# A change to a kernel

A Trainium2 kernel in raw Bass. Each change is traced through the code before it is run; then its result is given, and at the end why.

## The inputs

From the reference program:

~~~python
kernel_name = 'mk_adaln_d1_jaxref_r8_b8add2'
~~~

The reference program's inputs, by name, type and shape:

~~~text
L0_attn_x: float32 [8, 512, 128]
L0_attn_W_in: float32 [256, 128]
L0_attn_conv_w: float32 [128, 3]
L0_attn_W_x: float32 [96, 128]
L0_attn_W_dt: float32 [128, 64]
L0_attn_b_dt: float32 [128]
L0_attn_A_log: float32 [128, 16]
L0_attn_D_param: float32 [128]
L0_attn_W_C: float32 [128, 16]
L0_attn_W_out: float32 [128, 128]
L0_ffn_gate_w: float32 [2, 128]
L0_ffn_w1: float32 [2, 128, 512]
L0_ffn_b1: float32 [2, 512]
L0_ffn_w2: float32 [2, 512, 128]
L0_ffn_b2: float32 [2, 128]
L0_ffn_sw1: float32 [128, 512]
L0_ffn_sb1: float32 [512]
L0_ffn_sw2: float32 [512, 128]
L0_ffn_sb2: float32 [128]
L0_c: float32 [8, 128]
L0_wmod: float32 [128, 768]
~~~

## The kernel

This version passes the check below.

~~~python
from contextlib import ExitStack
import numpy as np
import concourse.bass as bass
from concourse import mybir
FP32 = mybir.dt.float32
ALU = mybir.AluOpType
ACT = mybir.ActivationFunctionType
BATCH, T, D = 8, 512, 128
STATES, RANK, HIDDEN, EXPERTS = 16, 64, 512, 2
NETS = EXPERTS + 1
HCH = HIDDEN // 128
TILES = NETS * HCH
PAIR = 2
GROUPS = STATES // PAIR
ADDS = GROUPS - 1
LN_EPS, DT_EPS, GATE_FLOOR = 1e-5, 1e-5, 0.25
A_RING = 3
BU_RING = 4
S_RING = 4
G_RING = 3
EARLY_TILES = 5
LATE_TILES = TILES - EARLY_TILES
POOL_GROUPS = (0, 3, 6)
DVE_GROUPS = tuple(g for g in range(GROUPS) if g not in POOL_GROUPS)
COLS = {}
_at = 0
for _name, _n in (("conv", 3), ("b_dt", 1), ("a_log", STATES), ("d", 1), ("b1", TILES), ("b2", NETS),
                  ("c", BATCH), ("gate", EXPERTS)):
    COLS[_name] = (_at, _at + _n)
    _at += _n
N_COLS = _at
CHUNKS = T // 128
AHEAD = 2
X_LOADS = [(0, 1), (1, 2), (2, 4), (4, 6), (6, 8)]
XN_BANKS = 3
PE_TAPS = 2
TAPS = 3
DT_RING = 2
def adaln_kernel(nc, x, xT, cols, conv_rows, wsq, wmod, wlow, w1, w2, ident, b_dram, outT):
    ctx = ExitStack()
    with ctx:
        def sb(name, shape, dt=FP32):
            return ctx.enter_context(nc.sbuf_tensor(name, shape, dt))
        def sem(name):
            return ctx.enter_context(nc.semaphore(name))
        cols_sb = sb("cols_sb", [128, N_COLS])
        wsq_sb = sb("wsq_sb", [128, 3 * D + STATES])
        wmod_sb = sb("wmod_sb", [128, 6 * D])
        wlow_sb = sb("wlow_sb", [RANK, 4 * D])
        w1_sb = sb("w1_sb", [128, NETS, HIDDEN])
        w2_sb = sb("w2_sb", [128, NETS, HCH, D])
        ident_sb = sb("ident_sb", [128, 128])
        conv_rep = sb("conv_rep", [128, TAPS, D])
        w_taps = sb("w_taps", [128, TAPS, D])
        cen = sb("cen", [128, 128])
        mean_mat = sb("mean_mat", [128, 128])
        gate_diff = sb("gate_diff", [128, 1])
        gate_rep = sb("gate_rep", [128, 128])
        m_dt = sb("m_dt", [128, D])
        m_c = sb("m_c", [128, D])
        a_pos = sb("a_pos", [128, STATES])
        a_neg = sb("a_neg", [128, STATES])
        b2_sum = sb("b2_sum", [128, 1])
        b2_gb = sb("b2_gb", [128, BATCH])
        c_silu = sb("c_silu", [128, BATCH])
        mod = sb("mod", [128, 6, BATCH])
        g_sign = sb("g_sign", [128, 2, BATCH])
        g_size = sb("g_size", [128, 2, BATCH])
        ones_col = sb("ones_col", [128, 1])
        eps_col = sb("eps_col", [128, 1])
        def col(name, i=0, n=1):
            return cols_sb[:, COLS[name][0] + i:COLS[name][0] + i + n]
        w_xc, w_z, w_out = (wsq_sb[:, k * D:(k + 1) * D] for k in range(3))
        w_b = wsq_sb[:, 3 * D:3 * D + STATES]
        x_res = sb("x_res", [128, BATCH * T])
        xs_all = sb("xs_all", [128, BATCH * T])
        zs_all = sb("zs_all", [128, BATCH * T])
        conv_all, h1_all = xs_all, zs_all
        a_stats = sb("a_stats", [128, BATCH * CHUNKS, 6])
        a_mean = sb("a_mean", [128, BATCH * CHUNKS])
        a_diff = sb("a_diff", [128, BATCH * CHUNKS])
        a_var = sb("a_var", [128, BATCH * CHUNKS])
        a_rstd = sb("a_rstd", [128, BATCH * CHUNKS])
        half_neg = sb("half_neg", [128, BATCH * CHUNKS])
        dt_ring = sb("dt_ring", [128, DT_RING, T])
        dt_log = sb("dt_log", [128, T])
        u_two = sb("u_two", [128, 2, T])
        b_sb = sb("b_sb", [STATES, T])
        b_rep = sb("b_rep", [128, GROUPS, PAIR, T])
        bu_ring = sb("bu_ring", [128, BU_RING, PAIR, T])
        s_ring = sb("s_ring", [128, S_RING, PAIR, T])
        x_tok = s_ring[:].rearrange("p r s t -> p (r s t)").rearrange("p (b c d) -> p b c d", b=BATCH, c=CHUNKS)
        s_acc = sb("s_acc", [128, PAIR, T])
        s_sum = sb("s_sum", [128, T])
        y_sb = sb("y_sb", [128, T])
        x2_two = sb("x2_two", [128, 2, T])
        sq2 = sb("sq2", [128, T])
        rstd_sb = sb("rstd_sb", [128, T])
        x2_norm = sb("x2_norm", [128, T])
        h2 = sb("h2", [128, NETS, T])
        g_ring = sb("g_ring", [128, G_RING, T])
        net_sb = sb("net_sb", [128, T])
        out_sb = sb("out_sb", [128, T])
        bank = ctx.enter_context(nc.psum_tensor("bank", [128, 8, 512], FP32))
        prep = bank[:, 3, :]
        u_ps, b_bank = bank[:, 3, :], bank[0:STATES, 5, :]
        net_out, misc = bank[:, 6, :], bank[:, 7, :]
        ld_cols, ld_wsq, ld_wmod, ld_wlow = sem("ld_cols"), sem("ld_wsq"), sem("ld_wmod"), sem("ld_wlow")
        ld_w1, ld_w2, ld_ident, ld_xT = sem("ld_w1"), sem("ld_w2"), sem("ld_ident"), sem("ld_xT")
        ld_conv, taps_set = sem("ld_conv"), sem("taps_set")
        ld_x = [sem(f"ld_x_{n}") for n in range(len(X_LOADS))]
        cen_set, consts_set, gate_sub, gate_set = sem("cen_set"), sem("consts_set"), sem("gate_sub"), sem("gate_set")
        cond_done, mod_mm, mod_step, mod_done = sem("cond_done"), sem("mod_mm"), sem("mod_step"), sem("mod_done")
        low_mm, low_done, a_exp_done, a_ready = sem("low_mm"), sem("low_done"), sem("a_exp_done"), sem("a_ready")
        stats_done, moments_done, rstd_done = sem("stats_done"), sem("moments_done"), sem("rstd_done")
        xn_done, xnt_mm, h1_done, xc_mm, z_mm = sem("xn_done"), sem("xnt_mm"), sem("h1_done"), sem("xc_mm"), sem("z_mm")
        conv_mid, conv_done, zs_done, xs_done = sem("conv_mid"), sem("conv_done"), sem("zs_done"), sem("xs_done")
        b_mm, b_copied, b_stored, dt_mm = sem("b_mm"), sem("b_copied"), sem("b_stored"), sem("dt_mm")
        b_loaded = [sem(f"b_loaded_{g}") for g in range(GROUPS)]
        dt_abs, dt_relu, dt_exp, dt_ln, dt_done = (sem("dt_abs"), sem("dt_relu"), sem("dt_exp"), sem("dt_ln"),
                                                   sem("dt_done"))
        u_done, u_copied, decay_done, scan_done = sem("u_done"), sem("u_copied"), sem("decay_done"), sem("scan_done")
        bu_dve, bu_pool, added, sum_done = sem("bu_dve"), sem("bu_pool"), sem("added"), sem("sum_done")
        last_added = sem("last_added")
        c_mm, cs_done, y_done, o_mm = sem("c_mm"), sem("cs_done"), sem("y_done"), sem("o_mm")
        attn_done, x2_done, cen2_mm, sq2_done = sem("attn_done"), sem("x2_done"), sem("cen2_mm"), sem("sq2_done")
        var2_mm, ln2_done, rstd2_done = sem("var2_mm"), sem("ln2_done"), sem("rstd2_done")
        xn2_done, h2_done, gate_mm = sem("xn2_done"), sem("h2_done"), sem("gate_mm")
        first_done, second_done = sem("first_done"), sem("second_done")
        hid_mm, hid_done, net_mm, net_scaled = sem("hid_mm"), sem("hid_done"), sem("net_mm"), sem("net_scaled")
        out_done, stored = sem("out_done"), sem("stored")
        LAST = BATCH - 1
        def seq(tile, b):
            return tile[:, b * T:(b + 1) * T]
        def var_bank(j):
            return bank[:, 4 if j < LAST else 0, :]
        def hidden_bank(n):
            return bank[:, 4 + n % 2, :]
        def wait_bu(eng, i, g):
            if g in POOL_GROUPS:
                eng.wait_ge(bu_pool, len(POOL_GROUPS) * i + POOL_GROUPS.index(g) + 1)
            else:
                eng.wait_ge(bu_dve, len(DVE_GROUPS) * i + DVE_GROUPS.index(g) + 1)
        def wait_bu_slot(eng, i, g):
            before = GROUPS * i + g - BU_RING
            if before >= 0:
                eng.wait_ge(scan_done, PAIR * before + PAIR)
        block = ctx.enter_context(nc.Block())
        @block.sync
        def _(sp):
            x_v = x.rearrange("b (c p) d -> p b c d", p=128)
            def load_x(n):
                first, end = X_LOADS[n]
                sp.dma_start(x_tok[:, first:end], x_v[:, first:end]).then_inc(ld_x[n], 16)
            def store_b(p):
                sp.wait_ge(b_copied, p + 1)
                sp.dma_start(b_dram[p], b_sb[:]).then_inc(b_stored, 16)
            def spread_b(p, g):
                if g == 0:
                    sp.wait_ge(b_stored, 16 * (p + 1))
                if p > 0:
                    wait_bu(sp, p - 1, g)
                rows = b_dram[p, PAIR * g:PAIR * g + PAIR, :].partition_broadcast(128)
                sp.dma_start(b_rep[:, g], rows).then_inc(b_loaded[g], 16)
            def store_out(f):
                sp.wait_ge(out_done, f + 1)
                sp.dma_start(outT[:, f * T:(f + 1) * T], out_sb[:]).then_inc(stored, 16)
            load_x(0)
            sp.dma_start(ident_sb[:], ident).then_inc(ld_ident, 16)
            load_x(1)
            sp.dma_start(wsq_sb[:], wsq).then_inc(ld_wsq, 16)
            sp.dma_start(conv_rep[:], conv_rows.partition_broadcast(128)).then_inc(ld_conv, 16)
            load_x(2)
            sp.dma_start(wlow_sb[:], wlow).then_inc(ld_wlow, 16)
            load_x(3)
            load_x(4)
            sp.dma_start(w1_sb[:], w1).then_inc(ld_w1, 16)
            sp.dma_start(w2_sb[:], w2).then_inc(ld_w2, 16)
            sp.dma_start(x_res[:], xT).then_inc(ld_xT, 16)
            store_b(0)
            for g in range(GROUPS):
                spread_b(0, g)
            store_b(1)
            for i in range(BATCH + 2):
                for g in range(GROUPS):
                    if i + 1 < BATCH:
                        spread_b(i + 1, g)
                    if g == 4 and 0 <= i - 2:
                        store_out(i - 2)
                if i + 2 < BATCH:
                    store_b(i + 2)
            sp.wait_ge(stored, 16 * BATCH)
        @block.tensor
        def _(pe):
            def transposes(b):
                pe.wait_ge(xn_done, CHUNKS * (b + 1))
                if b >= XN_BANKS:
                    pe.wait_ge(h1_done, b - XN_BANKS + 1)
                for c in range(CHUNKS):
                    last = nc.tensor.transpose(bank[:, b % XN_BANKS, c * 128:(c + 1) * 128], x_tok[:, b, c], ident_sb[:])
                last.then_inc(xnt_mm, 1)
            def project(b):
                pe.wait_ge(h1_done, b + 1)
                out = bank[:, 4 + b % 2, :]
                if b - 2 >= PE_TAPS:
                    pe.wait_ge(conv_done, 2 * (b - 1 - PE_TAPS))
                elif b >= 2:
                    pe.wait_ge(xs_done, b - 1)
                if b >= PE_TAPS:
                    nc.tensor.matmul(out, w_xc, seq(h1_all, b), start=True, stop=True).then_inc(xc_mm, 1)
                else:
                    if b == 0:
                        pe.wait_ge(taps_set, 1)
                    h1 = seq(h1_all, b)
                    nc.tensor.matmul(out, w_taps[:, 1], h1, start=True, stop=False)
                    nc.tensor.matmul(out[:, 1:T], w_taps[:, 0], h1[:, 0:T - 1], start=False, stop=False)
                    nc.tensor.matmul(out[:, 0:T - 1], w_taps[:, 2], h1[:, 1:T], start=False, stop=True).then_inc(xc_mm, 1)
                if b >= 2:
                    pe.wait_ge(zs_done, b - 1)
                nc.tensor.matmul(bank[:, 6 + b % 2, :], w_z, seq(h1_all, b), start=True, stop=True).then_inc(z_mm, 1)
            pe.wait_ge(ld_wmod, 16)
            pe.wait_ge(cond_done, 1)
            for m in range(6):
                last = nc.tensor.matmul(prep[:, m * BATCH:(m + 1) * BATCH], wmod_sb[:, m * D:(m + 1) * D], c_silu[:],
                                        start=True, stop=True)
            last.then_inc(mod_mm, 1)
            pe.wait_ge(ld_ident, 16)
            for b in range(AHEAD):
                transposes(b)
            pe.wait_ge(ld_wlow, 16)
            nc.tensor.matmul(prep[:, D:2 * D], wlow_sb[:, 0:D], wlow_sb[:, D:2 * D], start=True, stop=True)
            nc.tensor.matmul(prep[:, 2 * D:3 * D], wlow_sb[:, 2 * D:3 * D], wlow_sb[:, 3 * D:4 * D],
                             start=True, stop=True).then_inc(low_mm, 1)
            pe.wait_ge(ld_wsq, 16)
            for b in range(BATCH):
                project(b)
                if b + AHEAD < BATCH:
                    transposes(b + AHEAD)
                if b == 1:
                    pe.wait_ge(mod_step, 1)
                    pe.wait_ge(low_done, 2)
                    pe.wait_ge(xs_done, 1)
                    nc.tensor.matmul(prep[0:STATES], w_b, seq(xs_all, 0), start=True, stop=True).then_inc(b_mm, 1)
                if b == 2:
                    pe.wait_ge(b_copied, 1)
                    nc.tensor.matmul(prep, m_dt[:], seq(xs_all, 0), start=True, stop=True).then_inc(dt_mm, 1)
            pe.wait_ge(ld_w1, 16)
            pe.wait_ge(ld_w2, 16)
            pe.wait_ge(gate_set, 1)
            pe.wait_ge(cen_set, 2)
            pe.wait_ge(conv_done, 2 * (BATCH - PE_TAPS))
            pe.wait_ge(xs_done, BATCH)
            pe.wait_ge(zs_done, BATCH)
            def b_projection(p, f):
                if f >= 0:
                    pe.wait_ge(hid_done, TILES * (f + 1))
                elif p > 1:
                    pe.wait_ge(b_copied, p)
                nc.tensor.matmul(b_bank, w_b, seq(xs_all, p), start=True, stop=True).then_inc(b_mm, 1)
            def dt_projection(p, j):
                if j >= 0:
                    pe.wait_ge(first_done, j + 1)
                elif p > 1:
                    pe.wait_ge(dt_done, p)
                nc.tensor.matmul(misc, m_dt[:], seq(xs_all, p), start=True, stop=True).then_inc(dt_mm, 1)
            def c_projection(j):
                pe.wait_ge(dt_done, min(j + 3, BATCH))
                if j >= 1:
                    pe.wait_ge(first_done, j)
                nc.tensor.matmul(misc, m_c[:], seq(xs_all, j), start=True, stop=True).then_inc(c_mm, 1)
            def out_projection(j):
                pe.wait_ge(y_done, j + 1)
                nc.tensor.matmul(misc, w_out, y_sb[:], start=True, stop=True).then_inc(o_mm, 1)
            def centre2(j):
                pe.wait_ge(x2_done, j + 1)
                nc.tensor.matmul(misc, cen[:], x2_two[:, j % 2], start=True, stop=True).then_inc(cen2_mm, 1)
            def variance2(j):
                pe.wait_ge(sq2_done, j + 1)
                if j == LAST:
                    pe.wait_ge(scan_done, STATES * BATCH)
                elif j > 0:
                    pe.wait_ge(hid_done, TILES * j - 1)
                nc.tensor.matmul(var_bank(j), mean_mat[:], sq2[:], start=True, stop=True).then_inc(var2_mm, 1)
            def gate(j):
                pe.wait_ge(h2_done, j + 1)
                pe.wait_ge(xn2_done, j + 1)
                nc.tensor.matmul(misc, gate_rep[:], h2[:, 0], start=True, stop=True).then_inc(gate_mm, 1)
            def hidden(b, t):
                n = TILES * b + t
                if t == 0:
                    pe.wait_ge(h2_done, b + 1)
                if t == HCH:
                    pe.wait_ge(first_done, b + 1)
                if t == 2 * HCH:
                    pe.wait_ge(second_done, b + 1)
                if n >= 2:
                    pe.wait_ge(hid_done, n - 1)
                if t == 1:
                    pe.wait_ge(b_copied, min(b + 4, BATCH))
                e, m = divmod(t, HCH)
                nc.tensor.matmul(hidden_bank(n), w1_sb[:, e, m * 128:(m + 1) * 128], h2[:, e],
                                 start=True, stop=True).then_inc(hid_mm, 1)
            def output(b, t):
                n = TILES * b + t
                if t == 0 and b > 0:
                    pe.wait_ge(net_scaled, b)
                pe.wait_ge(hid_done, n + 1)
                e, m = divmod(t, HCH)
                nc.tensor.matmul(net_out, w2_sb[:, e, m], g_ring[:, n % G_RING],
                                 start=(t == 0), stop=(t == TILES - 1)).then_inc(net_mm, 1)
            def expert_tile(b, t):
                hidden(b, t)
                if t:
                    output(b, t - 1)
                if t == TILES - 1:
                    output(b, t)
            def last_steps():
                j, f = LAST, LAST - 1
                expert_tile(f, EARLY_TILES)
                expert_tile(f, EARLY_TILES + 1)
                out_projection(j)
                expert_tile(f, EARLY_TILES + 2)
                centre2(j)
                expert_tile(f, EARLY_TILES + 3)
                variance2(j)
                for t in range(EARLY_TILES + 4, TILES - 1):
                    expert_tile(f, t)
                gate(j)
                expert_tile(f, TILES - 1)
                for t in range(TILES):
                    expert_tile(j, t)
            for i in range(BATCH):
                j, f = i - 1, i - 2
                mix, rest = 0 <= j < BATCH, 0 <= f
                for s in range(STATES):
                    if i == 0 and s == 1:
                        b_projection(1, f)
                        dt_projection(1, j)
                    if mix and s == 2:
                        c_projection(j)
                    if mix and s == 5:
                        out_projection(j)
                    if mix and s == 7:
                        centre2(j)
                    if mix and s == 8:
                        variance2(j)
                    if i + 2 < BATCH and s == 8:
                        b_projection(i + 2, f)
                    if rest and s < LATE_TILES:
                        expert_tile(f, EARLY_TILES + s)
                    if mix and s == 11:
                        gate(j)
                    if mix and s >= STATES - EARLY_TILES:
                        expert_tile(j, s - (STATES - EARLY_TILES))
                    if i + 2 < BATCH and s == 13:
                        dt_projection(i + 2, j)
                    if i == LAST and s == 14:
                        c_projection(LAST)
            last_steps()
        @block.scalar
        def _(act):
            act.dma_start(cols_sb[:], cols).then_inc(ld_cols, 16)
            act.dma_start(wmod_sb[:], wmod).then_inc(ld_wmod, 16)
            act.wait_ge(ld_cols, 16)
            nc.scalar.activation(c_silu[:], col("c", 0, BATCH), ACT.Silu).then_inc(cond_done, 1)
            def modulate(b):
                act.wait_ge(xnt_mm, b + 1)
                nc.scalar.activation(seq(h1_all, b), bank[:, b % XN_BANKS, :], ACT.Identity, bias=mod[:, 0, b:b + 1],
                                     scale=mod[:, 1, b:b + 1]).then_inc(h1_done, 1)
            def middle_tap(b):
                act.wait_ge(xc_mm, b + 1)
                nc.scalar.activation(seq(conv_all, b), bank[:, 4 + b % 2, :], ACT.Copy,
                                     scale=col("conv", 1)).then_inc(conv_mid, 1)
            def silu_z(b):
                act.wait_ge(z_mm, b + 1)
                nc.scalar.activation(seq(zs_all, b), bank[:, 6 + b % 2, :], ACT.Silu).then_inc(zs_done, 1)
            def silu_conv(b):
                act.wait_ge(conv_done, 2 * (b - PE_TAPS) + 2)
                nc.scalar.activation(seq(xs_all, b), seq(conv_all, b), ACT.Silu).then_inc(xs_done, 1)
            def silu_xc(b):
                act.wait_ge(xc_mm, b + 1)
                nc.scalar.activation(seq(xs_all, b), bank[:, 4 + b % 2, :], ACT.Silu).then_inc(xs_done, 1)
            def copy_b(p, projected):
                act.wait_ge(b_mm, p + 1)
                if p > 0:
                    act.wait_ge(b_stored, 16 * p)
                nc.scalar.activation(b_sb[:], projected, ACT.Copy).then_inc(b_copied, 1)
            def dt_absolute(p, projected):
                act.wait_ge(dt_mm, p + 1)
                if p > 0:
                    act.wait_ge(dt_done, p)
                nc.scalar.activation(dt_log[:], projected, ACT.Abs, bias=col("b_dt")).then_inc(dt_abs, 1)
            def dt_exponential(p):
                act.wait_ge(dt_abs, p + 1)
                nc.scalar.activation(dt_log[:], dt_log[:], ACT.Exp, scale=-1.0).then_inc(dt_exp, 1)
            def dt_positive(p, projected):
                act.wait_ge(dt_abs, p + 1)
                nc.scalar.activation(projected, projected, ACT.Relu, bias=col("b_dt")).then_inc(dt_relu, 1)
            def dt_logarithm(p):
                act.wait_ge(dt_exp, p + 1)
                nc.scalar.activation(dt_log[:], dt_log[:], ACT.Ln, bias=ones_col[:]).then_inc(dt_ln, 1)
            def copy_u(p):
                act.wait_ge(u_done, p + 1)
                if p > 0:
                    act.wait_ge(bu_dve, len(DVE_GROUPS) * p)
                nc.scalar.activation(u_ps, u_two[:, p % 2], ACT.Copy).then_inc(u_copied, 1)
            def decay(q):
                i, n = divmod(q, STATES)
                if n == 0:
                    act.wait_ge(dt_done, i + 1)
                if q >= A_RING:
                    act.wait_ge(scan_done, q - A_RING + 1)
                nc.scalar.activation(bank[:, q % A_RING, :], dt_ring[:, i % DT_RING], ACT.Exp,
                                     scale=a_neg[:, n:n + 1]).then_inc(decay_done, 1)
            act.wait_ge(mod_done, 1)
            for b in range(AHEAD):
                modulate(b)
            for b in range(BATCH):
                if b > PE_TAPS:
                    silu_conv(b - 1)
                if b < PE_TAPS:
                    silu_xc(b)
                else:
                    middle_tap(b)
                silu_z(b)
                if b + AHEAD < BATCH:
                    modulate(b + AHEAD)
                if b == 2:
                    copy_b(0, prep[0:STATES])
                if b == 3:
                    dt_absolute(0, prep)
                    dt_positive(0, prep)
                    act.wait_ge(consts_set, 3)
                    nc.scalar.preload_act_table_set("natural_log_exp_and_others")
                    dt_exponential(0)
                    nc.scalar.activation(a_pos[:], col("a_log", 0, STATES), ACT.Exp).then_inc(a_exp_done, 1)
                    dt_logarithm(0)
                    act.wait_ge(a_exp_done, 1)
                    nc.scalar.activation(a_neg[:], a_pos[:], ACT.Copy, scale=-1.0).then_inc(a_ready, 1)
                if b == 6:
                    copy_u(0)
            silu_conv(BATCH - 1)
            nc.scalar.preload_act_table_set("natural_log_exp_and_others")
            act.wait_ge(a_ready, 1)
            decay(0)
            decay(1)
            def square2(j):
                act.wait_ge(cen2_mm, j + 1)
                nc.scalar.activation(sq2[:], misc, ACT.Square).then_inc(sq2_done, 1)
            def rstd2(j):
                act.wait_ge(var2_mm, j + 1)
                nc.scalar.activation(var_bank(j), var_bank(j), ACT.Ln, bias=eps_col[:]).then_inc(ln2_done, 1)
                act.wait_ge(ln2_done, j + 1)
                if j > 0:
                    act.wait_ge(xn2_done, j)
                nc.scalar.activation(rstd_sb[:], var_bank(j), ACT.Exp, scale=-0.5).then_inc(rstd2_done, 1)
            def modulate2(j):
                act.wait_ge(xn2_done, j + 1)
                if j > 0:
                    act.wait_ge(hid_mm, TILES * (j - 1) + HCH)
                    act.wait_ge(first_done, j)
                    act.wait_ge(second_done, j)
                nc.scalar.activation(h2[:, 0], x2_norm[:], ACT.Identity, bias=mod[:, 3, j:j + 1],
                                     scale=mod[:, 4, j:j + 1]).then_inc(h2_done, 1)
            def relu(b, t):
                n = TILES * b + t
                act.wait_ge(hid_mm, n + 1)
                if n >= G_RING:
                    act.wait_ge(net_mm, n - G_RING + 1)
                nc.scalar.activation(g_ring[:, n % G_RING], hidden_bank(n), ACT.Relu,
                                     bias=col("b1", t)).then_inc(hid_done, 1)
            def scale_net(f):
                act.wait_ge(net_mm, TILES * f + TILES)
                if f > 0:
                    act.wait_ge(out_done, f)
                nc.scalar.activation(net_sb[:], net_out, ACT.Identity, bias=b2_gb[:, f:f + 1],
                                     scale=mod[:, 5, f:f + 1]).then_inc(net_scaled, 1)
            def last_steps():
                j, f = LAST, LAST - 1
                for t in range(EARLY_TILES, EARLY_TILES + 3):
                    relu(f, t)
                square2(j)
                relu(f, EARLY_TILES + 3)
                rstd2(j)
                for t in range(EARLY_TILES + 4, TILES - 1):
                    relu(f, t)
                modulate2(j)
                relu(f, TILES - 1)
                scale_net(f)
                for t in range(TILES):
                    relu(j, t)
                scale_net(j)
            for i in range(BATCH):
                j, f = i - 1, i - 2
                mix, rest = 0 <= j < BATCH, 0 <= f
                for s in range(STATES):
                    q = STATES * i + s + A_RING - 1
                    if q < STATES * BATCH:
                        decay(q)
                    if i == 0 and s == 2:
                        copy_b(1, b_bank)
                    if i == 0 and s == 3:
                        dt_absolute(1, misc)
                        dt_exponential(1)
                        dt_positive(1, misc)
                        dt_logarithm(1)
                    if rest and s < LATE_TILES:
                        relu(f, EARLY_TILES + s)
                    if mix and s == 7:
                        square2(j)
                    if rest and s == 7:
                        scale_net(f)
                    if mix and s == 9:
                        rstd2(j)
                    if mix and s == 10:
                        modulate2(j)
                    if mix and s >= STATES - EARLY_TILES:
                        relu(j, s - (STATES - EARLY_TILES))
                    if i + 2 < BATCH and s == 10:
                        copy_b(i + 2, b_bank)
                    if i + 1 < BATCH and s == 12:
                        copy_u(i + 1)
                    if i + 2 < BATCH and s == 14:
                        dt_absolute(i + 2, misc)
                    if i + 2 < BATCH and s == 15:
                        dt_exponential(i + 2)
                        dt_positive(i + 2, misc)
                    if 1 <= i and i + 1 < BATCH and s == 0:
                        dt_logarithm(i + 1)
            last_steps()
        @block.vector
        def _(dve):
            nc.vector.memset(ones_col[:], 1.0).then_inc(consts_set, 1)
            nc.vector.memset(eps_col[:], LN_EPS).then_inc(consts_set, 1)
            nc.vector.memset(mean_mat[:], 1.0 / D).then_inc(cen_set, 1)
            nc.vector.memset(half_neg[:], -0.5).then_inc(consts_set, 1)
            dve.wait_ge(ld_ident, 16)
            nc.vector.tensor_scalar(cen[:], ident_sb[:], 1.0 / D, None, ALU.subtract).then_inc(cen_set, 1)
            def statistics(n):
                first, end = X_LOADS[n]
                dve.wait_ge(ld_x[n], 16)
                for b in range(first, end):
                    for c in range(CHUNKS):
                        last = nc.vector.bn_stats(a_stats[:, CHUNKS * b + c], x_tok[:, b, c])
                last.then_inc(stats_done, 1)
                g = slice(CHUNKS * first, CHUNKS * end)
                even, odd = a_stats[:, g, 0:3], a_stats[:, g, 3:6]
                dve.wait_ge(stats_done, n + 1)
                nc.vector.tensor_tensor(a_mean[:, g], even[:, :, 1], odd[:, :, 1], ALU.add)
                nc.vector.tensor_tensor(a_diff[:, g], even[:, :, 1], odd[:, :, 1], ALU.subtract)
                nc.vector.scalar_tensor_tensor(a_var[:, g], even[:, :, 2], D * LN_EPS, odd[:, :, 2],
                                               ALU.add, ALU.add).then_inc(moments_done, 1)
                dve.wait_ge(moments_done, 3 * n + 1)
                nc.vector.tensor_scalar(a_mean[:, g], a_mean[:, g], 0.5, None, ALU.mult)
                nc.vector.scalar_tensor_tensor(a_diff[:, g], a_diff[:, g], 0.25, a_diff[:, g],
                                               ALU.mult, ALU.mult).then_inc(moments_done, 1)
                dve.wait_ge(moments_done, 3 * n + 2)
                nc.vector.scalar_tensor_tensor(a_var[:, g], a_var[:, g], 1.0 / D, a_diff[:, g],
                                               ALU.mult, ALU.add).then_inc(moments_done, 1)
            def normalise(b):
                for n, (first, end) in enumerate(X_LOADS):
                    if first <= b < end:
                        dve.wait_ge(rstd_done, n + 1)
                for c in range(CHUNKS):
                    at = CHUNKS * b + c
                    nc.vector.tensor_scalar(x_tok[:, b, c], x_tok[:, b, c], a_mean[:, at:at + 1],
                                            a_rstd[:, at:at + 1], ALU.subtract, ALU.mult).then_inc(xn_done, 1)
            def convolve(b):
                xc, out = bank[:, 4 + b % 2, :], seq(conv_all, b)
                dve.wait_ge(conv_mid, b - PE_TAPS + 1)
                nc.vector.scalar_tensor_tensor(out[:, 1:T], xc[:, 0:T - 1], col("conv", 0), out[:, 1:T],
                                               ALU.mult, ALU.add).then_inc(conv_done, 1)
                dve.wait_ge(conv_done, 2 * (b - PE_TAPS) + 1)
                nc.vector.scalar_tensor_tensor(out[:, 0:T - 1], xc[:, 1:T], col("conv", 2), out[:, 0:T - 1],
                                               ALU.mult, ALU.add).then_inc(conv_done, 1)
            def modulation():
                dve.wait_ge(mod_mm, 1)
                dve.wait_ge(ld_cols, 16)
                mps = prep[:, 0:6 * BATCH].rearrange("p (m b) -> p m b", b=BATCH)
                nc.vector.tensor_copy(mod[:], mps).then_inc(mod_step, 1)
                nc.vector.tensor_tensor(b2_sum[:], col("b2", 0), col("b2", 1), ALU.add).then_inc(mod_step, 1)
                dve.wait_ge(mod_step, 2)
                gates, scales = mod[:, 2:6:3], mod[:, 1:5:3]
                nc.vector.tensor_scalar(scales, scales, 1.0, None, ALU.add).then_inc(mod_step, 1)
                nc.vector.tensor_scalar(g_sign[:], gates, 0.0, 2.0, ALU.is_ge, ALU.mult).then_inc(mod_step, 1)
                nc.vector.tensor_scalar(g_size[:], gates, -1.0, GATE_FLOOR, ALU.mult, ALU.max).then_inc(mod_step, 1)
                nc.vector.tensor_tensor(b2_sum[:], b2_sum[:], col("b2", 2), ALU.add).then_inc(mod_step, 1)
                dve.wait_ge(mod_step, 6)
                nc.vector.tensor_tensor(g_size[:], gates, g_size[:], ALU.max).then_inc(mod_step, 1)
                dve.wait_ge(mod_step, 7)
                nc.vector.scalar_tensor_tensor(gates, g_sign[:], -1.0, g_size[:], ALU.add, ALU.mult).then_inc(mod_step, 1)
                dve.wait_ge(mod_step, 8)
                nc.vector.tensor_scalar(b2_gb[:], mod[:, 5], b2_sum[:], None, ALU.mult).then_inc(mod_done, 1)
            def low_products():
                dve.wait_ge(low_mm, 1)
                nc.vector.tensor_copy(m_dt[:], prep[:, D:2 * D]).then_inc(low_done, 1)
                nc.vector.tensor_copy(m_c[:], prep[:, 2 * D:3 * D]).then_inc(low_done, 1)
                nc.vector.tensor_tensor(gate_diff[:], col("gate", 0), col("gate", 1), ALU.subtract).then_inc(gate_sub, 1)
                dve.wait_ge(gate_sub, 1)
                nc.vector.tensor_copy(gate_rep[:], gate_diff[:].to_broadcast([128, 128])).then_inc(gate_set, 1)
            def dt_sum(p, projected):
                dve.wait_ge(dt_ln, p + 1)
                dve.wait_ge(dt_relu, p + 1)
                if p >= DT_RING:
                    dve.wait_ge(decay_done, STATES * (p - DT_RING + 1))
                    dve.wait_ge(u_done, p - DT_RING + 1)
                nc.vector.scalar_tensor_tensor(dt_ring[:, p % DT_RING], dt_log[:], DT_EPS, projected,
                                               ALU.add, ALU.add).then_inc(dt_done, 1)
            statistics(0)
            modulation()
            statistics(1)
            normalise(0)
            statistics(2)
            normalise(1)
            low_products()
            normalise(2)
            normalise(3)
            statistics(3)
            normalise(4)
            normalise(5)
            statistics(4)
            normalise(6)
            for b in range(PE_TAPS, BATCH):
                convolve(b)
                if b == PE_TAPS:
                    normalise(7)
                    dt_sum(0, prep)
            def multiply(i, g):
                dve.wait_ge(u_copied, i + 1)
                dve.wait_ge(b_loaded[g], 16 * (i + 1))
                wait_bu_slot(dve, i, g)
                nc.vector.tensor_tensor(bu_ring[:, (GROUPS * i + g) % BU_RING], b_rep[:, g],
                                        u_ps.unsqueeze(1).to_broadcast([128, PAIR, T]), ALU.mult).then_inc(bu_dve, 1)
            def scan(i, n):
                q, g = STATES * i + n, n // PAIR
                group = GROUPS * i + g
                if n % PAIR == 0:
                    wait_bu(dve, i, g)
                    if group >= S_RING:
                        b, k = divmod(group - S_RING, GROUPS)
                        dve.wait_ge(added, ADDS * b + max(k, 1))
                dve.wait_ge(decay_done, q + 1)
                nc.vector.tensor_tensor_scan(s_ring[:, group % S_RING, n % PAIR], bank[:, q % A_RING, :],
                                             bu_ring[:, group % BU_RING, n % PAIR], 0.0,
                                             ALU.mult, ALU.add).then_inc(scan_done, 1)
            def last_sum():
                i, g = LAST, GROUPS - 1
                dve.wait_ge(scan_done, STATES * BATCH)
                dve.wait_ge(added, ADDS * i + g - 1)
                nc.vector.tensor_tensor(s_acc[:], s_acc[:], s_ring[:, (GROUPS * i + g) % S_RING],
                                        ALU.add).then_inc(last_added, 1)
                dve.wait_ge(last_added, 1)
                nc.vector.tensor_tensor(s_sum[:], s_acc[:, 0], s_acc[:, 1], ALU.add).then_inc(sum_done, 1)
            def combine(j):
                dve.wait_ge(c_mm, j + 1)
                dve.wait_ge(sum_done, j + 1)
                nc.vector.tensor_tensor(misc, misc, s_sum[:], ALU.mult).then_inc(cs_done, 1)
                dve.wait_ge(cs_done, j + 1)
                nc.vector.scalar_tensor_tensor(y_sb[:], seq(xs_all, j), col("d"), misc,
                                               ALU.mult, ALU.add).then_inc(y_done, 1)
            def residual1(j):
                dve.wait_ge(o_mm, j + 1)
                nc.vector.scalar_tensor_tensor(misc, misc, mod[:, 2, j:j + 1], seq(zs_all, j),
                                               ALU.mult, ALU.mult).then_inc(attn_done, 1)
                dve.wait_ge(attn_done, j + 1)
                if j >= 2:
                    dve.wait_ge(out_done, j - 1)
                if j == 0:
                    dve.wait_ge(ld_xT, 16)
                nc.vector.tensor_tensor(x2_two[:, j % 2], misc, seq(x_res, j), ALU.add).then_inc(x2_done, 1)
            def normalise2(j):
                dve.wait_ge(rstd2_done, j + 1)
                if j > 0:
                    dve.wait_ge(h2_done, j)
                nc.vector.tensor_tensor(x2_norm[:], misc, rstd_sb[:], ALU.mult).then_inc(xn2_done, 1)
            def mask_first(j):
                dve.wait_ge(gate_mm, j + 1)
                dve.wait_ge(h2_done, j + 1)
                if j > 0:
                    dve.wait_ge(hid_mm, TILES * (j - 1) + 2 * HCH)
                    dve.wait_ge(second_done, j)
                nc.vector.scalar_tensor_tensor(h2[:, 1], misc, 0.0, h2[:, 0], ALU.is_ge, ALU.mult).then_inc(first_done, 1)
            def last_second():
                dve.wait_ge(first_done, BATCH)
                dve.wait_ge(hid_mm, TILES * LAST)
                nc.vector.tensor_tensor(h2[:, 2], h2[:, 0], h2[:, 1], ALU.subtract).then_inc(second_done, 1)
            def last_residual():
                dve.wait_ge(net_scaled, BATCH)
                dve.wait_ge(stored, 16 * LAST)
                nc.vector.tensor_tensor(out_sb[:], net_sb[:], x2_two[:, LAST % 2], ALU.add).then_inc(out_done, 1)
            for i in range(BATCH + 2):
                j, f = i - 1, i - 2
                mix, scanning = 0 <= j < BATCH, i < BATCH
                for s in range(STATES):
                    if scanning and s == 0:
                        multiply(i, 1)
                    if scanning and s == 2:
                        multiply(i, 2)
                    if scanning and s == 5:
                        multiply(i, 4)
                    if scanning and s == 8:
                        multiply(i, 5)
                    if scanning and s == 10:
                        multiply(i, 7)
                    if scanning:
                        scan(i, s)
                    if i + 1 < BATCH and s == (5 if i == 0 else 2):
                        dt_sum(i + 1, misc)
                    if i == BATCH and s == 0:
                        last_sum()
                    if mix and s == 4:
                        combine(j)
                    if mix and s == 6:
                        residual1(j)
                    if mix and s == 10:
                        normalise2(j)
                    if mix and s == 12:
                        mask_first(j)
                        if j == LAST:
                            last_second()
            last_residual()
        @block.gpsimd
        def _(pool):
            def first_rstd(n):
                first, end = X_LOADS[n]
                g = slice(CHUNKS * first, CHUNKS * end)
                pool.wait_ge(moments_done, 3 * n + 3)
                nc.gpsimd.tensor_tensor(a_rstd[:, g], a_var[:, g], half_neg[:, g], ALU.pow).then_inc(rstd_done, 1)
            def multiply(i, g):
                pool.wait_ge(u_done, i + 1)
                pool.wait_ge(b_loaded[g], 16 * (i + 1))
                wait_bu_slot(pool, i, g)
                nc.gpsimd.tensor_tensor(bu_ring[:, (GROUPS * i + g) % BU_RING], b_rep[:, g],
                                        u_two[:, i % 2].unsqueeze(1).to_broadcast([128, PAIR, T]),
                                        ALU.mult).then_inc(bu_pool, 1)
            def make_u(p):
                pool.wait_ge(dt_done, p + 1)
                if p >= 2:
                    pool.wait_ge(u_copied, p - 1)
                    pool.wait_ge(bu_pool, len(POOL_GROUPS) * (p - 1))
                nc.gpsimd.tensor_tensor(u_two[:, p % 2], dt_ring[:, p % DT_RING], seq(xs_all, p), ALU.mult).then_inc(u_done, 1)
            def add(i, g):
                pool.wait_ge(scan_done, STATES * i + PAIR * g + PAIR)
                if g == 1:
                    if i > 0:
                        pool.wait_ge(sum_done, i)
                    first = s_ring[:, (GROUPS * i) % S_RING]
                else:
                    pool.wait_ge(added, ADDS * i + g - 1)
                    first = s_acc[:]
                nc.gpsimd.tensor_tensor(s_acc[:], first, s_ring[:, (GROUPS * i + g) % S_RING], ALU.add).then_inc(added, 1)
            def sum_pair(i):
                pool.wait_ge(added, ADDS * i + ADDS)
                if i > 0:
                    pool.wait_ge(cs_done, i)
                nc.gpsimd.tensor_tensor(s_sum[:], s_acc[:, 0], s_acc[:, 1], ALU.add).then_inc(sum_done, 1)
            def residual2(f):
                pool.wait_ge(net_scaled, f + 1)
                if f > 0:
                    pool.wait_ge(stored, 16 * f)
                nc.gpsimd.tensor_tensor(out_sb[:], net_sb[:], x2_two[:, f % 2], ALU.add).then_inc(out_done, 1)
            def mask_second(j):
                pool.wait_ge(first_done, j + 1)
                if j > 0:
                    pool.wait_ge(hid_mm, TILES * j)
                nc.gpsimd.tensor_tensor(h2[:, 2], h2[:, 0], h2[:, 1], ALU.subtract).then_inc(second_done, 1)
            pool.wait_ge(consts_set, 3)
            for n in range(len(X_LOADS)):
                first_rstd(n)
                if n == 0:
                    pool.wait_ge(ld_conv, 16)
                    pool.wait_ge(ld_wsq, 16)
                    nc.gpsimd.tensor_tensor(w_taps[:], conv_rep[:], w_xc.unsqueeze(1).to_broadcast([128, TAPS, D]),
                                            ALU.mult).then_inc(taps_set, 1)
            pool.wait_ge(xs_done, 1)
            make_u(0)
            multiply(0, 0)
            for i in range(BATCH + 1):
                j, f = i - 1, i - 2
                scanning = i < BATCH
                for s in range(STATES):
                    if s == 0 and scanning and i > 0:
                        add(i - 1, GROUPS - 1)
                        sum_pair(i - 1)
                    if scanning and s == 1:
                        multiply(i, 3)
                    if s == (9 if i == 0 else 3) and i + 1 < BATCH:
                        make_u(i + 1)
                    if scanning and s in (4, 6, 8, 10, 12, 14):
                        add(i, s // 2 - 1)
                    if scanning and s == 7:
                        multiply(i, 6)
                    if 0 <= f < LAST and s == 9:
                        residual2(f)
                    if i + 1 < BATCH and s == 11:
                        multiply(i + 1, 0)
                    if 0 <= j < LAST and s == 14:
                        mask_second(j)
def kernel(**inputs):
    import concourse.bacc as bacc
    from concourse.bass_utils import run_bass_kernel_spmd
    g = {k: np.asarray(v) for k, v in inputs.items()}
    def put(a):
        return np.ascontiguousarray(a)
    x = g["L0_attn_x"]
    w_x = g["L0_attn_W_x"]
    w_c_pad = np.zeros((RANK, 2 * D), np.float32)
    w_c_pad[:STATES, :D] = w_x[RANK + STATES:]
    w_c_pad[:STATES, D:] = g["L0_attn_W_C"].T
    w1 = np.stack([g["L0_ffn_sw1"], *g["L0_ffn_w1"]], 1)
    w2 = np.stack([g["L0_ffn_sw2"], *g["L0_ffn_w2"]], 0)
    b1 = np.stack([g["L0_ffn_sb1"], *g["L0_ffn_b1"]], 0)
    b2 = np.stack([g["L0_ffn_sb2"], *g["L0_ffn_b2"]], 0)
    arrays = {
        "x": x,
        "xT": x.reshape(BATCH * T, D).T,
        "cols": np.concatenate([g["L0_attn_conv_w"], g["L0_attn_b_dt"][:, None], g["L0_attn_A_log"],
                                g["L0_attn_D_param"][:, None], b1.reshape(TILES, 128).T, b2.T, g["L0_c"].T,
                                g["L0_ffn_gate_w"].T], 1),
        "conv_rows": g["L0_attn_conv_w"].T,
        "wsq": np.concatenate([g["L0_attn_W_in"].T, g["L0_attn_W_out"].T, w_x[RANK:RANK + STATES].T], 1),
        "wmod": g["L0_wmod"],
        "wlow": np.concatenate([w_x[:RANK], g["L0_attn_W_dt"].T, w_c_pad], 1),
        "w1": w1,
        "w2": w2.reshape(NETS, HCH, 128, D).transpose(2, 0, 1, 3),
        "ident": np.eye(128, dtype=np.float32),
    }
    nc = bacc.Bacc("TRN2", target_bir_lowering=False, num_devices=1)
    arrays = {f"in_{k}": put(v) for k, v in arrays.items()}
    aps = [nc.dram_tensor(k, v.shape, mybir.dt.from_np(v.dtype), kind="ExternalInput").ap() for k, v in arrays.items()]
    b_dram = nc.dram_tensor("b_dram", (BATCH, STATES, T), FP32).ap()
    outT = nc.dram_tensor("outT", (D, BATCH * T), FP32, kind="ExternalOutput").ap()
    adaln_kernel(nc, *aps, b_dram, outT)
    r = run_bass_kernel_spmd(nc, [arrays], core_ids=[0])
    return put(r.results[0]["outT"].reshape(D, BATCH, T).transpose(1, 2, 0))
~~~

## The check

Each version is built for the chip and then run in the instruction-level simulator with its race detector on. The run must end, and the outputs must be finite and agree with the reference within bounds. A version can fail by a data race, a semaphore race, a deadlock, NaN or inf, wrong values, a read of memory that it has not written, or a refusal by the build. The simulator fills memory that was never written with NaN and refuses most reads of bytes that still belong to an earlier tile.

## Change 1, to the kernel above

~~~diff
--- before.py
+++ after.py
@@ -99,8 +99,7 @@
         x2_norm = sb("x2_norm", [128, T])
         h2 = sb("h2", [128, NETS, T])
         g_ring = sb("g_ring", [128, G_RING, T])
-        net_sb = sb("net_sb", [128, T])
-        out_sb = sb("out_sb", [128, T])
+        net_two = sb("net_two", [128, 2, T])
         bank = ctx.enter_context(nc.psum_tensor("bank", [128, 8, 512], FP32))
         prep = bank[:, 3, :]
         u_ps, b_bank = bank[:, 3, :], bank[0:STATES, 5, :]
@@ -128,7 +127,8 @@
         xn2_done, h2_done, gate_mm = sem("xn2_done"), sem("h2_done"), sem("gate_mm")
         first_done, second_done = sem("first_done"), sem("second_done")
         hid_mm, hid_done, net_mm, net_scaled = sem("hid_mm"), sem("hid_done"), sem("net_mm"), sem("net_scaled")
-        out_done, stored = sem("out_done"), sem("stored")
+        x2_stored = [sem(f"x2_stored_{n}") for n in range(2)]
+        stored = [sem(f"stored_{n}") for n in range(2)]
         LAST = BATCH - 1
         def seq(tile, b):
             return tile[:, b * T:(b + 1) * T]
@@ -162,9 +162,9 @@
                     wait_bu(sp, p - 1, g)
                 rows = b_dram[p, PAIR * g:PAIR * g + PAIR, :].partition_broadcast(128)
                 sp.dma_start(b_rep[:, g], rows).then_inc(b_loaded[g], 16)
-            def store_out(f):
-                sp.wait_ge(out_done, f + 1)
-                sp.dma_start(outT[:, f * T:(f + 1) * T], out_sb[:]).then_inc(stored, 16)
+            def store_x2(j):
+                sp.wait_ge(x2_done, j + 1)
+                sp.dma_start(outT[:, j * T:(j + 1) * T], x2_two[:, j % 2]).then_inc(x2_stored[j % 2], 16)
             load_x(0)
             sp.dma_start(ident_sb[:], ident).then_inc(ld_ident, 16)
             load_x(1)
@@ -185,11 +185,13 @@
                 for g in range(GROUPS):
                     if i + 1 < BATCH:
                         spread_b(i + 1, g)
-                    if g == 4 and 0 <= i - 2:
-                        store_out(i - 2)
+                    if g == 4 and 0 <= i - 1 < BATCH:
+                        store_x2(i - 1)
                 if i + 2 < BATCH:
                     store_b(i + 2)
-            sp.wait_ge(stored, 16 * BATCH)
+            for n in range(2):
+                sp.wait_ge(x2_stored[n], 16 * BATCH // 2)
+                sp.wait_ge(stored[n], 16 * BATCH // 2)
         @block.tensor
         def _(pe):
             def transposes(b):
@@ -471,9 +473,9 @@
                                      bias=col("b1", t)).then_inc(hid_done, 1)
             def scale_net(f):
                 act.wait_ge(net_mm, TILES * f + TILES)
-                if f > 0:
-                    act.wait_ge(out_done, f)
-                nc.scalar.activation(net_sb[:], net_out, ACT.Identity, bias=b2_gb[:, f:f + 1],
+                if f >= 2:
+                    act.wait_ge(stored[f % 2], 16 * (f // 2))
+                nc.scalar.activation(net_two[:, f % 2], net_out, ACT.Identity, bias=b2_gb[:, f:f + 1],
                                      scale=mod[:, 5, f:f + 1]).then_inc(net_scaled, 1)
             def last_steps():
                 j, f = LAST, LAST - 1
@@ -664,7 +666,7 @@
                                                ALU.mult, ALU.mult).then_inc(attn_done, 1)
                 dve.wait_ge(attn_done, j + 1)
                 if j >= 2:
-                    dve.wait_ge(out_done, j - 1)
+                    dve.wait_ge(x2_stored[j % 2], 16 * (j // 2))
                 if j == 0:
                     dve.wait_ge(ld_xT, 16)
                 nc.vector.tensor_tensor(x2_two[:, j % 2], misc, seq(x_res, j), ALU.add).then_inc(x2_done, 1)
@@ -684,10 +686,6 @@
                 dve.wait_ge(first_done, BATCH)
                 dve.wait_ge(hid_mm, TILES * LAST)
                 nc.vector.tensor_tensor(h2[:, 2], h2[:, 0], h2[:, 1], ALU.subtract).then_inc(second_done, 1)
-            def last_residual():
-                dve.wait_ge(net_scaled, BATCH)
-                dve.wait_ge(stored, 16 * LAST)
-                nc.vector.tensor_tensor(out_sb[:], net_sb[:], x2_two[:, LAST % 2], ALU.add).then_inc(out_done, 1)
             for i in range(BATCH + 2):
                 j, f = i - 1, i - 2
                 mix, scanning = 0 <= j < BATCH, i < BATCH
@@ -718,7 +716,6 @@
                         mask_first(j)
                         if j == LAST:
                             last_second()
-            last_residual()
         @block.gpsimd
         def _(pool):
             def first_rstd(n):
@@ -756,9 +753,9 @@
                 nc.gpsimd.tensor_tensor(s_sum[:], s_acc[:, 0], s_acc[:, 1], ALU.add).then_inc(sum_done, 1)
             def residual2(f):
                 pool.wait_ge(net_scaled, f + 1)
-                if f > 0:
-                    pool.wait_ge(stored, 16 * f)
-                nc.gpsimd.tensor_tensor(out_sb[:], net_sb[:], x2_two[:, f % 2], ALU.add).then_inc(out_done, 1)
+                pool.wait_ge(x2_stored[f % 2], 16 * (f // 2 + 1))
+                pool.dma_start(outT[:, f * T:(f + 1) * T], net_two[:, f % 2], accum_op=ALU.add).then_inc(
+                    stored[f % 2], 16)
             def mask_second(j):
                 pool.wait_ge(first_done, j + 1)
                 if j > 0:
@@ -790,12 +787,13 @@
                         add(i, s // 2 - 1)
                     if scanning and s == 7:
                         multiply(i, 6)
-                    if 0 <= f < LAST and s == 9:
+                    if 0 <= f and s == 9:
                         residual2(f)
                     if i + 1 < BATCH and s == 11:
                         multiply(i + 1, 0)
                     if 0 <= j < LAST and s == 14:
                         mask_second(j)
+            residual2(LAST)
 def kernel(**inputs):
     import concourse.bacc as bacc
     from concourse.bass_utils import run_bass_kernel_spmd
~~~

### Trace

**Step 1. The hunks in order.**
- Buffers: `net_sb` and `out_sb` go, and `net_two` [128, 2, T] comes in.
- Semaphores: `out_done` and the single `stored` go. `x2_stored[0..1]` and `stored[0..1]` come in.
- Sync: `store_out` becomes `store_x2(j)`, which copies `x2_two[:, j % 2]` to `outT` and increments `x2_stored[j % 2]`.
- Sync loop: the call moves from index `i - 2` to `i - 1`, bounded by BATCH. The final waits cover four semaphores.
- Scalar: `scale_net` writes `net_two[:, f % 2]` and waits on `stored[f % 2]` for f >= 2.
- Vector `residual1`: the `out_done` wait becomes `x2_stored[j % 2] >= 16 * (j // 2)`.
- Vector: `last_residual` and its call are removed.
- Pool `residual2`: the add becomes an accumulating DMA into `outT`, incrementing `stored[f % 2]`.
- Pool loop: the guard loses `< LAST`, and `residual2(LAST)` follows the loop.

**Step 2. Names and space.** Does any line still use a removed name? The users of `out_done` were `store_out`, `scale_net`, `residual1`, `last_residual` and `residual2`, and all of them are rewritten or gone. `net_sb` and `out_sb` have no users left. SBUF changes by 4096 - 2048 - 2048 = 0 bytes per partition. Semaphores grow by two, from roughly ninety, against the 256 on the core, of which some are reserved.

**Step 3. Is the accumulating DMA legal?** It is `pool.dma_start(outT[...], net_two[:, f % 2], accum_op=ALU.add)`. The Trainium skill's DMA page ties per-element accumulate to the GpSimd-issued path, and this one is issued there. Both sides are FP32 and [128, 512], so there is no cast. The source is SBUF, not PSUM. Each destination element is named once, in runs of 2048 bytes, which is one descriptor per partition.

**Step 4. Coverage of outT.** `store_x2` runs for i = 1..8, giving j = 0..7. The Pool loop ends at i = 8, so f = i - 2 reaches 6. Despite the looser guard it therefore issues 0..6, and the tail issues 7. No batch is accumulated twice. Each column block gets x2 once and net once, and the sum is the old `net_sb + x2_two`.

**Step 5. Can an accumulate meet its block before x2 has landed?** The same DMA page warns that an accumulate beside another access of the same bytes loses data unless the earlier semaphore is awaited.
- f = 0 waits `x2_stored[0] >= 16`.
- f = 3 waits `x2_stored[1] >= 32`, which is stores 1 and 3.
- f = 7 waits `x2_stored[1] >= 64`, which is stores 1, 3, 5 and 7.

Could increments from two stores mix below a threshold? Store 2 waits `x2_done >= 3`. The write behind that count, `residual1(2)`, waits `x2_stored[0] >= 16`, so store 0 is complete before store 2 is issued. For j = 7, `residual1` waits for 48, so stores 1, 3 and 5 are complete. Only one store per semaphore is ever in flight, and the full count means landed data.

**Step 6. Reuse of x2_two.** The write of j = 2 goes to slot 0, whose readers are store 0 and `centre2(0)`. The store is covered by the new wait. The removed `out_done` wait guarded the old Pool read, which no longer exists. For the matmul, `residual1(2)` first waits `o_mm >= 3`. `out_projection(2)` is issued on PE after `centre2(0)`, and matmuls complete in program order. At j = 7, `last_steps` issues `out_projection(7)` after `centre2(5)` as well. Both readers are ordered before the write.

**Step 7. Reuse of net_two.** `scale_net(0)` and `scale_net(1)` write separate slots with no wait. `scale_net(2)` waits `stored[0] >= 16`, which is accumulate 0. `scale_net(6)` waits for 48, covering 0, 2 and 4. `scale_net(7)` waits `stored[1] >= 48`, covering 1, 3 and 5. Does the DMA read a finished slot? It waits `net_scaled >= f + 1`, incremented by that activation. Accumulate 2 cannot start before `scale_net(2)`, hence not before accumulate 0 has landed, so `stored[0]` is also fed by one DMA at a time.

**Step 8. Waits that left with the removed blocks.** Did `out_done` or the old `stored` carry an order for some other buffer?
- ACT into `h2[:, 0]` still waits `first_done`, `second_done` and `hid_mm`.
- `copy_u` waits `u_done` and `bu_dve`.
- DVE `dt_sum` waits `u_done` and `decay_done` explicitly.
- `last_sum` waits `added`, and `mask_first` waits `second_done`.
- SP refills `b_rep` only after `wait_bu`.
- PE reuses `net_out` after `net_scaled`.
- Pool writes of `s_sum` wait `cs_done`, and writes of `h2[:, 2]` wait `hid_mm`.

Each buffer has its own wait.

**Step 9. Does the earlier store on SP block its queue into a cycle?** At i = 1, g = 4, SP waits `x2_done >= 1`. DVE reaches `residual1(0)` at i = 1, s = 6. Before it lie `multiply(1, 1)`, `multiply(1, 2)` and `multiply(1, 4)`, whose `b_loaded` DMAs were issued in SP's i = 0 pass. `store_b(2)` was issued at the end of that pass too. The loads still behind SP, `spread_b(2, 5..7)`, serve batch 2. `residual1(2)`, at i = 3, needs store 0 from SP's i = 1. At i = 8 nothing is spread, and store 7 waits only on `residual1(7)`. The queue moves.

**Step 10. Pool and ACT cycles.** `scale_net(f)` at ACT i = f + 2, s = 7 needs accumulate f - 2, issued at Pool i = f, s = 9. Pool in turn needs `net_scaled(f)` and store f from SP's i = f + 1. At the tail, `scale_net(6)` needs accumulate 4, issued at Pool i = 6. Pool's own last wait for `net_scaled >= 8` has only accumulate 7 behind it, which nothing but SP's final wait needs. There is no cycle.

**Step 11. Unordered DMAs on outT.** Store 7 may overlap store 6, and store j may overlap an accumulate of an earlier batch. Their columns are `j*T:(j+1)*T`, which are disjoint bytes in every row although the row spans interleave in DRAM. True bytes never conflict. The Trainium skill does not say how the detector compares strided DRAM ranges, so a small doubt remains.

**Step 12. The end.** SP waits for 16 * 8 // 2 = 64 on each of four semaphores. Each receives four DMAs of 16, so the totals match and every write has landed.

**Step 13. Weighing.** No fault was found. The riskiest new access is the read-modify-write of `outT` by the Pool DMA, closed by `pool.wait_ge(x2_stored[f % 2], 16 * (f // 2 + 1))`. What remains is the detector's treatment of interleaved rows and the builder's acceptance of the accumulate form. The forecast is a pass.

Verdict before the run: it passes the check (chance of passing: 86 in 100).

### Result

The version passed the check. It also gave the right result on a Trainium2 chip.

## Why change 1 passed

A near version failed with a semaphore race:

~~~text
SemaphoreRace: Activation (I-1342) waits for semaphore $186 stored >= 16, which can be met by Pool (I-2759) (incremented it to 16) and also by Pool (I-2805) (incremented it to 32): on hardware the wait may pass after either.
~~~

From that version to this one:

~~~diff
--- before.py
+++ after.py
@@ -128,5 +128,6 @@
         first_done, second_done = sem("first_done"), sem("second_done")
         hid_mm, hid_done, net_mm, net_scaled = sem("hid_mm"), sem("hid_done"), sem("net_mm"), sem("net_scaled")
-        x2_stored, stored = sem("x2_stored"), sem("stored")
+        x2_stored = [sem(f"x2_stored_{n}") for n in range(2)]
+        stored = [sem(f"stored_{n}") for n in range(2)]
         LAST = BATCH - 1
         def seq(tile, b):
@@ -164,5 +165,5 @@
             def store_x2(j):
                 sp.wait_ge(x2_done, j + 1)
-                sp.dma_start(outT[:, j * T:(j + 1) * T], x2_two[:, j % 2]).then_inc(x2_stored, 16)
+                sp.dma_start(outT[:, j * T:(j + 1) * T], x2_two[:, j % 2]).then_inc(x2_stored[j % 2], 16)
             load_x(0)
             sp.dma_start(ident_sb[:], ident).then_inc(ld_ident, 16)
@@ -189,6 +190,7 @@
                 if i + 2 < BATCH:
                     store_b(i + 2)
-            sp.wait_ge(x2_stored, 16 * BATCH)
-            sp.wait_ge(stored, 16 * BATCH)
+            for n in range(2):
+                sp.wait_ge(x2_stored[n], 16 * BATCH // 2)
+                sp.wait_ge(stored[n], 16 * BATCH // 2)
         @block.tensor
         def _(pe):
@@ -473,5 +475,5 @@
                 act.wait_ge(net_mm, TILES * f + TILES)
                 if f >= 2:
-                    act.wait_ge(stored, 16 * (f - 1))
+                    act.wait_ge(stored[f % 2], 16 * (f // 2))
                 nc.scalar.activation(net_two[:, f % 2], net_out, ACT.Identity, bias=b2_gb[:, f:f + 1],
                                      scale=mod[:, 5, f:f + 1]).then_inc(net_scaled, 1)
@@ -665,5 +667,5 @@
                 dve.wait_ge(attn_done, j + 1)
                 if j >= 2:
-                    dve.wait_ge(x2_stored, 16 * (j - 1))
+                    dve.wait_ge(x2_stored[j % 2], 16 * (j // 2))
                 if j == 0:
                     dve.wait_ge(ld_xT, 16)
@@ -752,6 +754,7 @@
             def residual2(f):
                 pool.wait_ge(net_scaled, f + 1)
-                pool.wait_ge(x2_stored, 16 * (f + 1))
-                pool.dma_start(outT[:, f * T:(f + 1) * T], net_two[:, f % 2], accum_op=ALU.add).then_inc(stored, 16)
+                pool.wait_ge(x2_stored[f % 2], 16 * (f // 2 + 1))
+                pool.dma_start(outT[:, f * T:(f + 1) * T], net_two[:, f % 2], accum_op=ALU.add).then_inc(
+                    stored[f % 2], 16)
             def mask_second(j):
                 pool.wait_ge(first_done, j + 1)
~~~

The easiest place to break is a count shared by two DMAs in flight. `scale_net(2)` overwrites the slot of `net_two` that accumulate 0 reads, while accumulate 1 may also be running: it needs only `net_scaled` >= 2 and its x2 store.

The near version used one `stored` and waited `16 * (f - 1)`, which is 16 for f = 2. The message says that this wait can be met by Pool (I-2759) or by Pool (I-2805), which raise the count to 16 and to 32. Only `residual2` increments `stored`, so these are accumulates 0 and 1.

Here `act.wait_ge(stored[f % 2], 16 * (f // 2))` waits on the slot's own semaphore. Accumulate 2 needs `net_scaled` >= 3, so it follows `scale_net(2)`, which has waited for accumulate 0. Each `stored[n]` therefore has one DMA in flight at a time.

`x2_stored[j % 2]` works the same way through `residual1`. It also holds each accumulate back until its block's plain store has landed. A shared `x2_stored` had the same weakness in the near version, but the message does not name it (not run).

The message says that the wait may pass after either increment, and the Trainium skill's DMA page gives the reason: a DMA's engines finish independently, so two DMAs sharing a semaphore can fill a count before the earlier one has landed. One semaphore per in-flight slot avoids this.

The trace in hindsight. The forecast was right. Steps 5 and 7 decided it: they showed that each parity semaphore is fed by one DMA at a time, and that is exactly what the near version lacked. The recount agrees: waits of 16, 32 and 64 on `x2_stored` for f = 0, 3 and 7, 48 on `stored` for f = 6 and 7, and final totals of 64. The result settles the doubts in steps 11 and 13: the race detector accepted the interleaved column blocks of `outT`, and the builder accepted the accumulate form. The correct result on the chip is a separate observation and is consistent with the ordering. No step rested on left-out lines.

To carry over. When a double-buffered DMA output gets a completion wait, check whether two DMAs can be in flight on one semaphore. Trace that each slot's next DMA cannot be issued until that slot's previous full count has been awaited.
